# A change to a kernel

A Trainium2 kernel in raw Bass. Each change is traced through the code before it is run; then its result is given, and at the end why.

## The inputs

From the reference program:

~~~python
kernel_name = 'mk_xattn_ffn_d2_seqx_r8_34bc14'
~~~

The reference program's inputs, by name, type and shape:

~~~text
x: float32 [1, 1024, 128]
ctx_1024: float32 [1, 6404, 128]
mask_BxS2_ik0: int32 [1, 6404]
L0_xattn_Wq: float32 [128, 128]
L0_xattn_bq: float32 [128]
L0_xattn_Wk: float32 [128, 128]
L0_xattn_bk: float32 [128]
L0_xattn_Wv: float32 [128, 128]
L0_xattn_bv: float32 [128]
L0_ffn_norm_scale: float32 [128]
L0_ffn_wg: float32 [128, 16]
L0_ffn_bg: float32 [16]
L0_ffn_w1: float32 [16, 128, 256]
L0_ffn_b1: float32 [16, 256]
L0_ffn_w2: float32 [16, 128, 128]
L0_ffn_b2: float32 [16, 128]
L1_xattn_ln_l_w: float32 [128]
L1_xattn_ln_l_b: float32 [128]
L1_xattn_ln_c_w: float32 [128]
L1_xattn_ln_c_b: float32 [128]
L1_xattn_Wq: float32 [128, 1024]
L1_xattn_Wkv: float32 [128, 2048]
L1_xattn_Wo: float32 [1024, 128]
L1_xattn_bo: float32 [128]
L1_ffn_Wg: float32 [128, 8]
L1_ffn_We: float32 [8, 128, 128]
~~~

## The kernel

This version passes the check below. Parts that the changes do not touch are left out, as marked.

~~~python
import math
from contextlib import ExitStack
import concourse.bass as bass
from concourse import mybir
F32 = mybir.dt.float32
F16 = mybir.dt.float16
BF16 = mybir.dt.bfloat16
I32 = mybir.dt.int32
ALU = mybir.AluOpType
ACT = mybir.ActivationFunctionType
AX = mybir.AxisListType
P = 128
SQ = 1024
# ... lines 14 to 16 left out
KC = -(-SK // 512)
KT4 = 4 * KC
KPAD = KT4 * P
LAST = SK - (KT - 1) * P
D = 128
H = 16
W0 = 8
QUADS = H // 4
D1 = 64
VW = 2 * D1 + 1
VW0 = 2 * W0 + 1
# ... lines 28 to 39 left out
SA = 16.0
SW = 256.0
SCORE = SA * SA
# ... lines 43 to 48 left out
ENTRY_SPREAD = 0.98 * SPREAD / 2 * SCORE / W0
C_ID = 0
C_ROWSEL = C_ID + P
C_NLOW_K = C_ROWSEL + 4
C_NLOW_Q = C_NLOW_K + 1
C_ADD_K = C_NLOW_Q + 1
C_ADD_Q = C_ADD_K + 1
# ... lines 56 to 59 left out
C_N = C_VROW + 1
# ... lines 61 to 66 left out
def build(nc, x, ctx, ctx_t, mask, consts, mask_sel, w0, b0, bv0, norm_scale, wg0, bg0, ew0, b2,
          ln1, w1, wo, bo, wg1, we1, out):
    with ExitStack() as stack:
# ... lines 70 to 73 left out
        def sem(name):
            return stack.enter_context(nc.semaphore(name))
        cst = sb("cst", [P, C_N], F32)
        cn_hi = sb("cn_hi", [P, KPAD], F16)
        cn_lo = sb("cn_lo", [P, KPAD], F16)
        probs = sb("probs", [P, 2, SQ], F32)
        xres = sb("xres", [P, QT, D], F32)
        xhat = sb("xhat", [P, QT, D], F32)
        small = sb("small", [P, 1792], F32)
# ... lines 83 to 92 left out
        cT_hi = r.take(KPAD, F16)
        cT_lo = r.take(KPAD, F16)
        v0_at = r.at
        v0 = r.take(KT4 * H * (VW0 + 1), F16).rearrange("p (t h w) -> p t h w", h=H, w=VW0 + 1)
        w0_hi = r.take(2 * 512 + D, F16)
        w0_lo = r.take(2 * 512 + D, F16)
        xT_hi = r.take(SQ, F16)
        xT_lo = r.take(SQ, F16)
        msel = r.take(KC * P, F16)[0:KC, :]
        mask_rows = r.take(512, F16)[0:KC, :]
# ... lines 103 to 105 left out
        ks = r.take(QUADS * KPAD, F16).rearrange("p (g n) -> p g n", g=QUADS)
        assert r.at <= ARENA
        r = Region(arena, ks_at)
        c_raw = r.take(KT4 * D).rearrange("p (t d) -> p t d", d=D)
        cT = r.take(KPAD)
        r = Region(arena, qz_at)
        xb = r.take(2 * 512).rearrange("p (b n) -> p b n", b=2)
        yf = r.take(2 * 512).rearrange("p (b n) -> p b n", b=2)
# ... lines 114 to 118 left out
        probs0 = [probs[:, 0, :], probs[:, 1, :], r.take(SQ), r.take(SQ)]
        plow0 = [r.take(SQ, F16), r.take(SQ, F16)]
        w0f = probs[:, :, :].rearrange("p b n -> p (b n)")[:, 0:2 * 512 + D]
        kf = probs[:, :, :].rearrange("p b (c n) -> p (b c) n", n=512)
        qtmp = xhat[:, 0:4, :].rearrange("p t d -> p (t d)").bitcast(F16)
        mp = probs[:, :, :].rearrange("p b n -> p (b n)")[:, 0:KC * H * QT].rearrange(
# ... lines 125 to 133 left out
        xn = r.take(QT * D).rearrange("p (t d) -> p t d", d=D)
        gT = r.take(SQ)[0:E0, :]
        b2s = r.take(D)[0:E0, :]
        nscale = r.take(D)
        wg0s = r.take(E0)
        bg0s = r.take(E0)
        bos = r.take(D)
# ... lines 141 to 147 left out
        wos = r.take(8 * D).rearrange("p (c n) -> p c n", c=8)
        we1s = r.take(E1 * D)
        xT1 = r.take(SQ)
        bo1 = r.take(D)
# ... lines 152 to 158 left out
        probs1 = [probs[:, 0, :], probs[:, 1, :], r.take(SQ), r.take(SQ)]
# ... lines 160 to 175 left out
        b0s = r.take(2 * QUADS)
        qkcol = r.take(2 * QUADS)
# ... lines 178 to 196 left out
        bvs = r.take(D)
        ln1s = r.take(4)
        ln1c = r.take(4)
# ... lines 200 to 202 left out
        qbound = r.take(QUADS)
# ... lines 204 to 209 left out
        ident = cst[:, C_ID:C_ID + P]
        def rowsel(j):
            return cst[:, C_ROWSEL + j:C_ROWSEL + j + 1]
        S = psum("S", [P, 2, SQ], F32)
        A = psum("A", [P, 4, 512], F32)
        S4 = S[:, :, :].rearrange("p b (c n) -> p (b c) n", n=512)
        T4 = A[:, :, :]
        M4 = [S4[:, 0:2, :], S4[:, 2:4, :], T4[:, 0:2, :], T4[:, 2:4, :]]
# ... lines 218 to 220 left out
        ld_ctx_t = sem("ld_ctx_t")
# ... lines 222 to 230 left out
        dve_step = sem("dve_step")
        pool_step = sem("pool_step")
        w0_split = sem("w0_split")
        var_ready = sem("var_ready")
        std_ready = sem("std_ready")
        hat_ready = sem("hat_ready")
        hatT_ready = sem("hatT_ready")
        hatT_copied = sem("hatT_copied")
        latf_ready = sem("latf_ready")
        cT_hi_ready = sem("cT_hi_ready")
# ... lines 241 to 247 stand in the diff
        k0_hi = sem("k0_hi")
        k0_done = sem("k0_done")
        v0_psum = sem("v0_psum")
        v0_done = sem("v0_done")
        v0_hi = sem("v0_hi")
        v0_ones = sem("v0_ones")
        q0_psum = sem("q0_psum")
        q0_f = sem("q0_f")
        q0_done = sem("q0_done")
        bounds_ready = sem("bounds_ready")
# ... lines 258 to 260 left out
        mx_read = sem("mx_read")
# ... lines 262 to 308 left out
        PIECE = KPAD // 4
        block = stack.enter_context(nc.Block())
        @block.sync
        def _(sp):
            sp.dma_start(cst[:, :], consts).then_inc(ld_cst, 16)
# ... lines 314 to 325 left out
            with sp.Fori(0, E0 // EWBUF - 1) as i:
# ... lines 327 to 330 left out
            for dst, src in ((wos, wo), (we1s, we1), (bo1, bo), (wg1s, wg1)):
                sp.dma_start(dst, src).then_inc(ld_end, 16)
            sp.wait_ge(out_ready, 1)
            sp.dma_start(out.rearrange("(t p) d -> p t d", p=P), xres[:, :, :]).then_inc(stored, 16)
            sp.wait_ge(stored, 16)
        @block.gpsimd
        def _(pool):
            steps = [0]
            def step(ins):
                steps[0] += 1
# ... lines 341 to 346 stand in the diff
            step(nc.gpsimd.tensor_scalar(w1f, w1f, SW, None, ALU.mult))
            step(nc.gpsimd.tensor_copy(w1_hi, w1f))
            nc.gpsimd.tensor_tensor(w1_lo, w1f, w1_hi, ALU.subtract).then_inc(w1_split, 1)
            pool.sem_inc(proj_done, 3)
            def low(n, o, f, h):
                pool.wait_ge(proj_done, n + 3)
                pool.wait_ge(proj_read, n + 2)
                nc.gpsimd.tensor_tensor(o, f, h, ALU.subtract).then_inc(proj_done, 1)
            def slots1(h, b, c, u, first=None, last=False):
                n = h * PROJ + 3 * c + (2 if first is None else first)
                flat = proj_f.rearrange("p b n -> p (b n)")
                if u < 2:
                    k = k1[D1:P, b, bass.ds(512 * c + 256 * u, 256)]
                    low(n + u, k, proj_f[D1:P, u, :], k)
                elif u == 2 and not last:
                    v = v1[b][:, bass.ds(4 * c, 4), :]
                    low(n + 2, v[:, :, 0:D1], proj_f[:, 2, :].rearrange("p (t w) -> p t w", w=D1), v[:, :, D1:2 * D1])
                elif u == 2:
# ... lines 365 to 367 left out
                    nc.gpsimd.tensor_tensor(v[:, :, 0:D1], proj_f[:, 2, 0:2 * D1].rearrange("p (t w) -> p t w", w=D1),
                                            v[:, :, D1:2 * D1], ALU.subtract).then_inc(v1_last, 1)
                    pool.wait_ge(v1_last, h + 1)
                    v = v1[b][0:LAST, 4 * c + 2, :]
                    nc.gpsimd.tensor_tensor(v[:, 0:D1], proj_f[0:LAST, 2, 2 * D1:3 * D1], v[:, D1:2 * D1],
                                            ALU.subtract).then_inc(proj_done, 1)
                elif first is not None:
                    q = slice(first * 512, first * 512 + 512)
                    low(n + 3, q1_lo[:, b, q], flat[:, 0:512], q1_hi[:, b, q])
            def output1(h):
# ... lines 378 to 383 left out
                nc.gpsimd.tensor_tensor(acc_s, acc_f[:, :, 0:D1], acc_f[:, :, D1:2 * D1], ALU.add)\
# ... lines 385 to 387 left out
                nc.gpsimd.tensor_tensor(o1[:, :, bass.ds(D1 * h, D1)], acc_s,
                                        rec.unsqueeze(2).to_broadcast([P, QT, D1]), ALU.mult).then_inc(head_done, 1)
            def projections1(h, b, out_head=None):
# ... lines 391 to 395 left out
                with pool.Fori(2, KC - 1) as c:
# ... lines 397 to 405 left out
            with pool.Fori(1, H // 2 - 1) as pair:
# ... lines 407 to 415 left out
        def _(act):
            for dst, src, s in ((w0f, w0, ld_w0), (b0s, b0, ld_b0), (bvs, bv0, ld_b0),
                                (mask_i, mask, ld_mask), (msel_f, mask_sel, ld_mask), (cT, ctx_t, ld_ctx_t)):
                act.dma_start(dst, src).then_inc(s, 16)
            act_sqrt(act, 1, xstd, xvar)
            act.wait_ge(hatT_ready, 1)
            nc.scalar.activation(xT_hi, S[:, 0, :], ACT.Copy, scale=SA).then_inc(hatT_copied, 1)
            act.wait_ge(ld_ctx_t, 16)
            for i in range(4):
                nc.scalar.activation(cT_hi[:, i * PIECE:(i + 1) * PIECE], cT[:, i * PIECE:(i + 1) * PIECE],
                                     ACT.Copy, scale=SA).then_inc(cT_hi_ready, 1)
            act_sqrt(act, 2, cstd, cvar)
            act.sem_inc(yf_ready, 2)
# ... lines 429 to 463 stand in the diff
                    for u in range(4):
                        g = 4 * n + u
                        act.wait_ge(scores_ready[0], g + 1)
# ... lines 467 to 472 stand in the diff
            with act.Else():
                attention0(0, KC)
            act_sqrt(act, 3, xstd, xvar)
            act_sqrt(act, 4, xstd, xvar)
            act.wait_ge(hatT_ready, 2)
            nc.scalar.copy(fT, S[:, 0, :]).then_inc(hatT_copied, 1)
            act.wait_ge(gmax_done, 1)
            nc.scalar.activation(gate[:, :, :], lg[:, :, :], ACT.Exp).then_inc(gexp_done, 1)
            act.wait_ge(gateT_ready, 1)
            nc.scalar.copy(gT, S[0:E0, 0, :]).then_inc(gateT_copied, 1)
            nc.scalar.preload_act_table(ACT.Sigmoid)
            with act.Fori(0, E0 // EWBUF) as i:
                for b in range(EWBUF):
# ... lines 486 to 488 left out
                    nc.scalar.activation(fa[b % 2], S[:, 0, :], ACT.Identity, bias=ewb[:, b, 3 * P:3 * P + 1])\
                        .then_inc(a_raw, 1)
                    act.wait_ge(s_ready, e + 1)
                    nc.scalar.activation(fb[b % 2], S[:, 1, :], ACT.Identity, bias=ewb[:, b, 3 * P + 1:3 * P + 2])\
                        .then_inc(h_read, 1)
                    act.wait_ge(a_ready, e + 1)
                    nc.scalar.activation(fsig[b % 2], fa[b % 2], ACT.Sigmoid, scale=ALPHA).then_inc(sig_ready, 1)
# ... lines 496 to 498 left out
            nc.scalar.activation(probs[:, 0, :], S[:, 0, :], ACT.Identity, bias=ln1c[:, 1:2],
                                 scale=ln1c[:, 0:1]).then_inc(latf_ready, 1)
            nc.scalar.preload_act_table(ACT.Exp)
            def evacuate(n, out_hi, scale, width, at, bank, rows=P):
                act.wait_ge(proj_psum, n + 1)
                src = T4[0:rows, bank, 0:width]
                f = proj_f[0:rows, :, :].rearrange("p b n -> p (b n)")[:, at:at + width]
                nc.scalar.activation(out_hi, src if len(out_hi.shape) == 2 else src.rearrange(
                    "p (t w) -> p t w", w=D1), ACT.Copy, scale=scale).then_inc(proj_hi, 1)
                nc.scalar.activation(f, src, ACT.Copy, scale=scale).then_inc(proj_read, 1)
            def k1_slot(n, c, half, b, bank):
                act.wait_ge(proj_done, n + 3 - half)
                evacuate(n, k1[:, b, bass.ds(512 * c + 256 * half, 256)], 1.0 / SW, 256, 256 * half,
                         bank)
            def v1_slot(n, c, b, last, bank):
                act.wait_ge(proj_done, n + 1)
                if not last:
                    evacuate(n, v1[b][:, bass.ds(4 * c, 4), D1:2 * D1], 1.0 / SW, 4 * D1, 512, bank)
# ... lines 517 to 519 left out
                nc.scalar.activation(o[:, 4 * c:4 * c + 2, D1:2 * D1], T4[:, bank, 0:2 * D1].rearrange(
                    "p (t w) -> p t w", w=D1), ACT.Copy, scale=1.0 / SW)
                nc.scalar.activation(o[0:LAST, 4 * c + 2, D1:2 * D1], T4[0:LAST, bank, 2 * D1:3 * D1], ACT.Copy,
                                     scale=1.0 / SW).then_inc(proj_hi, 1)
                nc.scalar.activation(proj_f[:, 2, 0:3 * D1], T4[:, bank, 0:3 * D1], ACT.Copy,
                                     scale=1.0 / SW).then_inc(proj_read, 1)
            def q1_slot(n, half, b, bank):
                act.wait_ge(proj_done, n + 3)
                evacuate(n, q1_hi[:, b, half * 512:half * 512 + 512], 1.0 / SW, 512, 0, bank)
# ... lines 529 to 537 left out
            def exp1(g, u):
                act.wait_ge(scores_ready[1], g + 1)
                act.wait_ge(pv_done[1], g + 1)
                nc.scalar.activation(probs1[u % 4], S[:, u % 2, :], ACT.Exp, bias=shift1,
                                     scale=1.0 / (SCORE * math.sqrt(D1))).then_inc(exp_done[1], 1)
            def copy_sums(h):
                act.wait_ge(pv_done[1], (h + 1) * KT4 + 4)
                act.wait_ge(head_done, h + 1)
                for k in range(3):
                    q = slice(3 * k, min(3 * k + 3, QT))
                    w = (q.stop - q.start) * VW
                    last = nc.scalar.copy(acc_f[:, q, :], T4[:, k, 0:w].rearrange("p (q w) -> p q w", w=VW))
                last.then_inc(acc_copied, 1)
            def head1(h, hb, first_head=False, last_head=False):
                def chunk(c, first=None, last=False):
# ... lines 553 to 559 left out
                chunk(0, 0)
                chunk(1, 1)
                with act.Fori(2, KC - 1) as c:
                    chunk(c)
                chunk(KC - 1, last=True)
            act.sem_inc(exp_done[1], 2)
# ... lines 566 to 569 left out
            with act.Fori(2, KC - 1) as c:
# ... lines 571 to 578 left out
            with act.Fori(1, H // 2 - 1) as pair:
# ... lines 580 to 591 left out
            nc.scalar.activation(gate1[:, :, :], lg1[:, :, :], ACT.Exp).then_inc(gexp_done, 1)
        @block.tensor
        def _(pe):
# ... lines 595 to 605 left out
            pe.wait_ge(hatT_copied, 2)
            pe.sem_inc(tr_done, 2)
            def ctx_transposes(c, b):
                pe.wait_ge(xb_ready, c + 1)
                pe.wait_ge(yf_ready, c + 1)
                for u in range(4):
                    last = nc.tensor.transpose(S4[:, b, u * P:(u + 1) * P], xb[:, b, u * P:(u + 1) * P], ident)
                last.then_inc(tr_done, 1)
            with pe.Fori(0, KC // 2) as i:
                for b in range(2):
# ... lines 616 to 641 stand in the diff
                w = slice(g * P, (g + 1) * P)
                for half in range(2):
                    n = slice(half * 512, half * 512 + 512)
                    last = split_product(S[:, g % 2, n], w0_hi[:, w], w0_lo[:, w], xT_hi[:, n], xT_lo[:, n])
# ... lines 646 to 652 stand in the diff
            for j in range(4):
# ... lines 654 to 659 stand in the diff
                            pe.wait_ge(mx_read, (h * NC + c) * 4 + k + 1)
                            for m in range(2):
                                last = nc.tensor.matmul(M4[k][:, m, :], qz[:, h, (2 * k + m) * P:(2 * k + m + 1) * P],
                                                        ks[:, h // 4, bass.ds(512 * (C0 + c), 512)], start=True, stop=True)
                            last.then_inc(mx_psum, 1)
                for n in range(8):
                    pe.wait_ge(maxsel_ready, n + 1)
                    if n >= 4:
                        pe.wait_ge(maxT_read, n - 3)
                    for u in range(4):
                        last = nc.tensor.transpose(S4[:, n % 4, u * P:(u + 1) * P], maxsel[:, n % 2, u, :], ident)
                    last.then_inc(maxT_ready, 1)
                def scores0(g, u, quad, h, t):
                    pe.wait_ge(exp_done[0], g + 1)
                    for half in range(2):
                        last = nc.tensor.matmul(S[:, u % 2, half * 512:half * 512 + 512], ks[:, quad, bass.ds(P * t, P)],
                                                qz[:, h, half * 512:half * 512 + 512], start=True, stop=True)
                    last.then_inc(scores_ready[0], 1)
                def pv0(g, u, h, t, a):
                    pe.wait_ge(low_ready[0], g + 1)
                    for q in range(QT):
                        o = T4[:, a, q * VW0:(q + 1) * VW0]
                        nc.tensor.matmul(o, hi(probs0[u], q), v0[:, t, h, 0:VW0], start=False, stop=False,
                                         skip_group_check=True)
                        last = nc.tensor.matmul(o[:, W0:VW0], plow0[u % 2][:, q * P:(q + 1) * P], v0[:, t, h, W0:VW0],
                                                start=False, stop=False, skip_group_check=True)
# ... lines 686 to 692 stand in the diff
                def quad0(quad, last_quad):
                    for j in range(4):
                        h = quad * 4 + j
                        def chunk(c, last):
                            for u in range(4):
                                g = 4 * (h * NC + c) + u
                                t = 4 * (C0 + c) + u
                                if not last or u < 4 - AHEAD:
                                    scores0(g + AHEAD, u + AHEAD, quad, h, t + AHEAD)
                                elif j < 3 or not last_quad:
                                    scores0(g + AHEAD, u + AHEAD, quad + (j == 3), h + 1, 4 * C0 + u + AHEAD - 4)
# ... lines 704 to 706 left out
                        with pe.Fori(0, NC - 1) as c:
                            chunk(c, False)
                        chunk(NC - 1, True)
                with pe.Fori(0, QUADS - 1) as quad:
                    quad0(quad, False)
                quad0(QUADS - 1, True)
# ... lines 713 to 720 left out
            for t in range(QT):
                last = nc.tensor.matmul(T4[:, 2, t * E0:(t + 1) * E0], fT[:, t * P:(t + 1) * P], wg0s,
# ... lines 723 to 729 left out
            for t in range(QT):
                last = nc.tensor.matmul(T4[:, t // 4, (t % 4) * P:(t % 4 + 1) * P], gT[:, t * P:(t + 1) * P], b2s,
                                        start=True, stop=True)
            last.then_inc(b2_ready, 1)
            def expert_h(e, b, i):
                pe.wait_ge(ld_ew[b], 16 * i + 16)
                pe.wait_ge(h_read, e + 1)
                for ab in range(2):
                    for half in range(2):
                        n = slice(half * 512, half * 512 + 512)
# ... lines 740 to 742 left out
            def expert_y(e, b):
                pe.wait_ge(s_ready, e + 3)
                pe.wait_ge(y_added, e + 1)
                for t in range(QT):
                    last = nc.tensor.matmul(T4[:, t // 4, (t % 4) * P:(t % 4 + 1) * P], fs[:, t * P:(t + 1) * P],
# ... lines 748 to 750 left out
            with pe.Fori(0, E0 // EWBUF - 1) as i:
# ... lines 752 to 764 left out
            def free_bank(n, u, early):
# ... lines 766 to 771 left out
                return T4[:, 3 - u if early else 3, :]
            def k1_slot(h, n, c, half, early):
                bank = free_bank(n, half, early)
                k = bass.ds(512 * c + 256 * half, 256)
                split_product(bank[:, 0:256], wk1_hi[:, h, :], wk1_lo[:, h, :], cn_hi[:, k], cn_lo[:, k])\
                    .then_inc(proj_psum, 1)
            def v1_slot(h, n, c, last, early):
                bank = free_bank(n, 2, early)
                for u in range(3 if last else 4):
                    t = bass.ds(512 * c + P * u, P)
                    o = bank[:, u * D1:(u + 1) * D1]
                    nc.tensor.matmul(o, cn_hi[:, t], wv1_hi[:, h, :], start=(u == 0), stop=False, skip_group_check=True)
                    nc.tensor.matmul(o, cn_hi[:, t], wv1_lo[:, h, :], start=False, stop=False, skip_group_check=True)
                    end = nc.tensor.matmul(o, cn_lo[:, t], wv1_hi[:, h, :], start=False, stop=True,
                                           skip_group_check=True)
                end.then_inc(proj_psum, 1)
            def q1_slot(h, n, half, early):
                bank = free_bank(n, 3, early)
                k = slice(half * 512, half * 512 + 512)
# ... lines 791 to 800 left out
            def scores1(g, u, hb, t):
                pe.wait_ge(exp_done[1], g + 1)
                for half in range(2):
                    n = slice(half * 512, half * 512 + 512)
                    k = k1[:, hb, bass.ds(P * t, P)]
# ... lines 806 to 808 left out
            def pv1(g, u, hb, t, first):
                pe.wait_ge(low_ready[1], g + 1)
                for q in range(QT):
                    at = (q % 3) * VW
                    o = T4[:, q // 3, at:at + VW]
# ... lines 814 to 818 left out
            def head1(h, hb, first_head=False, last_head=False):
                def chunk(c, first=None, last=False):
# ... lines 821 to 834 left out
                chunk(0, 0)
                chunk(1, 1)
                with pe.Fori(2, KC - 1) as c:
                    chunk(c)
                chunk(KC - 1, last=True)
            pe.sem_inc(pv_done[1], 4)
# ... lines 841 to 843 left out
            with pe.Fori(2, KC - 1) as c:
# ... lines 845 to 853 left out
            with pe.Fori(1, H // 2 - 1) as pair:
# ... lines 855 to 867 left out
            for t in range(QT):
                for c in range(8):
                    last = nc.tensor.matmul(T4[:, t // 4, (t % 4) * P:(t % 4 + 1) * P], oT[:, c, t * P:(t + 1) * P],
# ... lines 871 to 874 left out
            for t in range(QT):
                last = nc.tensor.matmul(T4[:, 2, t * E1:(t + 1) * E1], xT1[:, t * P:(t + 1) * P], wg1s,
# ... lines 877 to 886 left out
        def _(dve):
            steps = [0]
            norms = [0]
            def step(ins):
                steps[0] += 1
                ins.then_inc(dve_step, 1)
                dve.wait_ge(dve_step, steps[0])
            def finish_stats(st, tmp, mean, var):
                step(nc.vector.tensor_tensor(mean, st[:, :, 1], st[:, :, 4], ALU.add))
                step(nc.vector.tensor_tensor(tmp, st[:, :, 1], st[:, :, 4], ALU.subtract))
                step(nc.vector.tensor_scalar(mean, mean, 0.5, None, ALU.mult))
                step(nc.vector.tensor_scalar(tmp, tmp, 0.5, None, ALU.mult))
                step(nc.vector.tensor_tensor(tmp, tmp, tmp, ALU.mult))
                step(nc.vector.tensor_tensor(var, st[:, :, 2], st[:, :, 5], ALU.add))
                step(nc.vector.tensor_scalar(var, var, 1.0 / D, EPS, ALU.mult, ALU.add))
                return nc.vector.tensor_tensor(var, var, tmp, ALU.add)
# ... lines 903 to 911 left out
            def layer_norm(src, dst, ready=None):
                row_stats(src)
                rsqrt_var(finish_stats(bst, stat[:, 0:QT], xmean, xvar), xstd, xrstd)
                for t in range(QT):
                    last = nc.vector.tensor_scalar(dst[:, t, :], src[:, t, :], xmean[:, t:t + 1], xrstd[:, t:t + 1],
                                                   ALU.subtract, ALU.mult)
# ... lines 918 to 925 left out
            step(nc.vector.tensor_scalar(w0f, w0f, SW, None, ALU.mult))
            step(nc.vector.tensor_copy(w0_hi, w0f))
            nc.vector.tensor_tensor(w0_lo, w0f, w0_hi, ALU.subtract).then_inc(w0_split, 1)
            dve.wait_ge(ld_mask, 32)
            nc.vector.tensor_scalar(mask_rows, mask_i, -MASKED, MASKED, ALU.mult, ALU.add)
            nc.vector.tensor_copy(msel, msel_f).then_inc(w0_split, 1)
            step(nc.vector.memset(bounds, -3.0e38))
            step(nc.vector.tensor_reduce(bounds[0:KC, 0:1], mask_rows, AX.X, ALU.max))
            dve.wait_ge(ld_b0, 32)
            dve.wait_ge(ld_cst, 16)
            nc.vector.tensor_reduce(bounds[:, 2:3], b0s[:, QUADS:2 * QUADS], AX.X, ALU.max, apply_absolute_value=True)
            for i, scale in ((0, SA / math.sqrt(W0)), (1, SA)):
                c = slice(i * QUADS, (i + 1) * QUADS)
                add = cst[:, C_ADD_Q if i == 0 else C_ADD_K:][:, 0:1]
                last = nc.vector.tensor_scalar(qkcol[:, c], b0s[:, c], scale, add, ALU.mult, ALU.add)
            step(nc.vector.tensor_scalar(ln1c, cst[:, C_LN:C_LN + 4], SA, None, ALU.mult))
            dve.wait_ge(hatT_copied, 1)
            nc.vector.scalar_tensor_tensor(out=xT_lo, in0=S[:, 0, :], scalar=SA, in1=xT_hi, op0=ALU.mult,
                                           op1=ALU.subtract).then_inc(hatT_copied, 1)
            dve.wait_ge(ld_ctx, 32)
            with dve.Fori(0, KC) as c:
                for u in range(4):
# ... lines 948 to 954 stand in the diff
                    t = 4 * c + u
# ... lines 956 to 1000 stand in the diff
                    dve.wait_ge(q0_done, g)
                step(nc.vector.tensor_copy(qtmp, probs[:, g % 2, :]))
                step(nc.vector.scalar_tensor_tensor(out=qtmp, in0=qtmp, scalar=cst[:, C_NLOW_Q:C_NLOW_Q + 1],
                                                    in1=probs[:, g % 2, :], op0=ALU.mult, op1=ALU.add))
                nc.vector.tensor_reduce(qbound[:, g:g + 1], qtmp, AX.X, ALU.max, apply_absolute_value=True)
                for j in range(4):
# ... lines 1007 to 1014 stand in the diff
            dve.wait_ge(boundsT_ready, 1)
            for j, (start, end, op) in enumerate(((0, KC - WINDOW, ALU.max), (KC - WINDOW, KC, ALU.max),
                                                  (P, 2 * P, ALU.add), (2 * P, 3 * P, ALU.max),
                                                  (3 * P, 4 * P, ALU.max))):
                last = nc.vector.tensor_reduce(decide[0:1, j:j + 1], S4[0:1, 0, start:end], AX.X, op)
            step(last)
            before, inside, weighted, bias, query, key, x_ok, y_ok = (decide[0:1, j:j + 1] for j in range(8))
            step(nc.vector.tensor_tensor(key, weighted, bias, ALU.add))
            step(nc.vector.tensor_tensor(key, key, query, ALU.mult))
            step(nc.vector.tensor_scalar(key, key, ENTRY_SPREAD / SA, None, ALU.is_lt))
            step(nc.vector.tensor_scalar(x_ok, before, MASKED / 2, None, ALU.is_lt))
            step(nc.vector.tensor_scalar(y_ok, inside, MASKED / 2, None, ALU.is_gt))
# ... lines 1027 to 1032 stand in the diff
                            dve.wait_ge(mx_psum, (h * NC + c) * 4 + k + 1)
                            nc.vector.tensor_reduce(mp[:, c, h, 2 * k:2 * k + 2], M4[k], AX.X, ALU.max)\
                                .then_inc(mx_read, 1)
                dve.wait_ge(mx_read, 4 * NC * H + 4)
                step(nc.vector.tensor_reduce(mx, mp.rearrange("p c h q -> p (h q) c"), AX.X, ALU.max))
                step(nc.vector.memset(maxsel, 0.0))
                for n in range(8):
                    g, half = n // 2, n % 2
                    if n >= 2:
                        dve.wait_ge(maxT_ready, n - 1)
                    m = mx[:, 4 * g * QT:4 * (g + 1) * QT].rearrange("p (j q) -> p q j", j=4)[:, 4 * half:4 * half + 4, :]
                    nc.vector.tensor_scalar(maxsel[:, n % 2, :, MAX_ROW::32], m, -1.0 / SCORE, SHIFT0, ALU.mult, ALU.add)\
                        .then_inc(maxsel_ready, 1)
                    dve.wait_ge(maxT_ready, n + 1)
                    for j in range(4):
                        o = qz[:, 4 * g + j, half * 512:half * 512 + 512]
                        last = nc.vector.scalar_tensor_tensor(out=o, in0=S4[:, n % 4, :], scalar=rowsel(j), in1=o,
                                                              op0=ALU.mult, op1=ALU.add)
                    last.then_inc(maxT_read, 1)
                for a in range(2):
                    nc.vector.memset(T4[:, a, 0:QT * VW0], 0.0).then_inc(acc_zero, 1)
                def low0(g, u):
                    dve.wait_ge(exp_done[0], g + 3)
                    dve.wait_ge(pv_done[0], g + 3)
                    nc.vector.tensor_tensor(plow0[u % 2], probs0[u], probs0[u].bitcast(BF16)[:, 1::2], ALU.subtract)\
                        .then_inc(low_ready[0], 1)
                def lows0(h, c):
                    for u in range(4):
                        low0(4 * (h * NC + c) + u, u)
                def output0(h, a):
                    acc = T4[:, a, 0:QT * VW0].rearrange("p (q w) -> p q w", w=VW0)
                    o = h0[:, :, bass.ds(W0 * h, W0)]
                    dve.wait_ge(pv_done[0], (h + 1) * (4 * NC) + 4)
                    dve.wait_ge(acc_read, 5 * h + 1)
                    nc.vector.tensor_scalar(rec, acc[:, :, 2 * W0], SA, None, ALU.mult).then_inc(acc_read, 1)
                    nc.vector.tensor_copy(o, acc[:, :, 0:W0]).then_inc(acc_read, 1)
                    dve.wait_ge(acc_read, 5 * h + 3)
                    nc.vector.reciprocal(rec, rec).then_inc(acc_read, 1)
                    nc.vector.tensor_tensor(o, acc[:, :, W0:2 * W0], o, ALU.add).then_inc(acc_read, 1)
                    dve.wait_ge(acc_read, 5 * h + 5)
                    nc.vector.tensor_tensor(o, o, rec.unsqueeze(2).to_broadcast([P, QT, W0]), ALU.mult).then_inc(acc_read, 1)
                    nc.vector.memset(T4[:, a, 0:QT * VW0], 0.0).then_inc(acc_zero, 1)
                def head0(h, a, last_head=False):
                    with dve.Fori(1, NC) as c:
# ... lines 1077 to 1080 left out
                dve.sem_inc(acc_read, 1)
                lows0(0, 0)
                with dve.Fori(0, H // 2 - 1) as pair:
# ... lines 1084 to 1095 left out
            step(nc.vector.tensor_tensor(xres[:, :, :], xres[:, :, :], h0[:, :, :], ALU.add))
            nc.vector.tensor_tensor(xres[:, :, :], xres[:, :, :], bvs.unsqueeze(1).to_broadcast([P, QT, D]), ALU.add)\
# ... lines 1098 to 1102 left out
            step(nc.vector.tensor_tensor(xmean, xmean, xmean, ALU.mult))
            rsqrt_var(nc.vector.tensor_tensor(xvar, xvar, xmean, ALU.add), xstd, xrstd)
            dve.wait_ge(ld_ffn0, 64)
            for t in range(QT):
                last = nc.vector.scalar_tensor_tensor(out=xn[:, t, :], in0=xhat[:, t, :], scalar=xrstd[:, t:t + 1],
                                                      in1=nscale, op0=ALU.mult, op1=ALU.mult)
            last.then_inc(hat_ready, 1)
            step(nc.vector.tensor_tensor(xres[:, :, :], xres[:, :, :], xhat[:, :, :], ALU.add))
            def ranks(src, n, rk, buf, k):
                gt = buf[:, 0:QT * n * n].rearrange("p (t e f) -> p t e f", e=n, f=n)
                eq = buf[:, QT * n * n:2 * QT * n * n].rearrange("p (t e f) -> p t e f", e=n, f=n)
                tri = cst[:, C_TRI:C_TRI + E0 * E0].rearrange("p (e f) -> p e f", e=E0)[:, 0:n, 0:n]
# ... lines 1115 to 1120 left out
                for t in range(QT):
                    last = nc.vector.tensor_tensor(eq[:, t, :, :], eq[:, t, :, :], tri, ALU.mult)
                step(last)
                step(nc.vector.tensor_tensor(gt, gt, eq, ALU.add))
                step(nc.vector.tensor_reduce(rk, gt, AX.X, ALU.add))
                step(nc.vector.tensor_scalar(rk, rk, k - 0.5, None, ALU.is_lt))
            dve.wait_ge(logits_ready, 1)
            step(nc.vector.tensor_tensor(lg[:, :, :], T4[:, 2, 0:QT * E0].rearrange("p (t e) -> p t e", e=E0),
                                         bg0s.unsqueeze(1).to_broadcast([P, QT, E0]), ALU.add))
            ranks(lg, E0, rank, fab, TOP0)
            step(nc.vector.tensor_reduce(gmax, lg[:, :, :], AX.X, ALU.max))
            nc.vector.tensor_tensor(lg[:, :, :], lg[:, :, :], gmax.unsqueeze(2).to_broadcast([P, QT, E0]),
                                    ALU.subtract).then_inc(gmax_done, 1)
            dve.wait_ge(gexp_done, 1)
            step(nc.vector.tensor_tensor(gate[:, :, :], gate[:, :, :], rank[:, :, :], ALU.mult))
            step(nc.vector.tensor_reduce(gsum, gate[:, :, :], AX.X, ALU.add))
            step(nc.vector.reciprocal(grec, gsum))
            nc.vector.tensor_tensor(gate[:, :, :], gate[:, :, :], grec.unsqueeze(2).to_broadcast([P, QT, E0]),
                                    ALU.mult).then_inc(gates_ready, 1)
            y8 = T4[:, 0:2, :].rearrange("p b (t d) -> p (b t) d", d=D)
            dve.wait_ge(b2_ready, 1)
            step(nc.vector.tensor_tensor(xres[:, :, :], xres[:, :, :], y8, ALU.add))
            dve.sem_inc(h_read, 1)
            dve.sem_inc(y_added, 1)
            dve.sem_inc(s_ready, 2)
            dve.sem_inc(glu_done, 2)
# ... lines 1147 to 1151 left out
            def expert_s(e, b):
                dve.wait_ge(sig_ready, e + 1)
                nc.vector.tensor_tensor(fsig[b], fsig[b], fa[b], ALU.mult).then_inc(glu_done, 1)
                dve.wait_ge(glu_done, e + 3)
                dve.wait_ge(b_ready, e + 1)
                nc.vector.scalar_tensor_tensor(out=fs, in0=fb[b], scalar=1.0, in1=fsig[b], op0=ALU.add, op1=ALU.mult)\
                    .then_inc(s_ready, 1)
            def expert_add(e):
                dve.wait_ge(y_ready, e + 1)
                for t in range(QT):
                    last = nc.vector.scalar_tensor_tensor(out=xres[:, t, :], in0=y8[:, t, :],
                                                          scalar=gate[:, t, bass.ds(e, 1)], in1=xres[:, t, :],
                                                          op0=ALU.mult, op1=ALU.add)
# ... lines 1165 to 1170 left out
            with dve.Fori(1, E0 // 2) as i:
# ... lines 1172 to 1190 left out
            step(nc.vector.tensor_copy(lat_hi, probs[:, 0, :]))
            nc.vector.tensor_tensor(lat_lo, probs[:, 0, :], lat_hi, ALU.subtract).then_inc(hatT_copied, 2)
            dve.sem_inc(proj_read, 1)
            dve.sem_inc(head_done, 1)
# ... lines 1195 to 1198 left out
            def low1(g, u):
                dve.wait_ge(clipped, g + 1)
                dve.wait_ge(pv_done[1], g + 3)
                nc.vector.tensor_tensor(plow1[u % 2], probs1[u], probs1[u].bitcast(BF16)[:, 1::2], ALU.subtract)\
                    .then_inc(low_ready[1], 1)
            def head1(h, first_head=False, last_head=False):
                def chunk(c, last=False):
# ... lines 1206 to 1210 left out
                chunk(0)
                if not first_head:
                    reciprocals(h - 1)
                with dve.Fori(1, KC - 1) as c:
                    chunk(c)
                chunk(KC - 1, True)
            def reciprocals(h):
                dve.wait_ge(acc_copied, h + 1)
                nc.vector.tensor_scalar(rec, acc_f[:, :, 2 * D1], SA, None, ALU.mult).then_inc(acc_rec, 1)
# ... lines 1220 to 1223 left out
            with dve.Fori(1, H - 1) as h:
# ... lines 1225 to 1229 left out
            step(nc.vector.tensor_tensor(xres[:, :, :], xres[:, :, :], y8, ALU.add))
            step(nc.vector.tensor_tensor(xres[:, :, :], xres[:, :, :], bo1.unsqueeze(1).to_broadcast([P, QT, D]),
                                         ALU.add))
            layer_norm(xres, xhat, hat_ready)
            dve.wait_ge(logits_ready, 2)
            step(nc.vector.tensor_copy(lg1[:, :, :], T4[:, 2, 0:QT * E1].rearrange("p (t e) -> p t e", e=E1)))
            step(nc.vector.tensor_reduce(gmax, lg1[:, :, :], AX.X, ALU.max))
            nc.vector.tensor_tensor(lg1[:, :, :], lg1[:, :, :], gmax.unsqueeze(2).to_broadcast([P, QT, E1]),
                                    ALU.subtract).then_inc(gmax_done, 1)
            dve.wait_ge(gexp_done, 2)
            for passes in range(2):
                step(nc.vector.tensor_reduce(gsum, gate1[:, :, :], AX.X, ALU.add))
                if passes == 1:
                    step(nc.vector.tensor_scalar(gsum, gsum, 1e-9, None, ALU.add))
                step(nc.vector.reciprocal(grec, gsum))
                step(nc.vector.tensor_tensor(gate1[:, :, :], gate1[:, :, :],
                                             grec.unsqueeze(2).to_broadcast([P, QT, E1]), ALU.mult))
                if passes == 0:
                    ranks(gate1, E1, rank1, probs[:, 0, :], TOP1)
                    step(nc.vector.tensor_tensor(gate1[:, :, :], gate1[:, :, :], rank1[:, :, :], ALU.mult))
            for t in range(QT):
                dve.wait_ge(ex1_ready, t + 1)
                for e in range(E1):
                    last = nc.vector.scalar_tensor_tensor(
                        out=xres[:, t, :], in0=S[:, t % 2, e * P:(e + 1) * P], scalar=gate1[:, t, e:e + 1],
                        in1=xres[:, t, :], op0=ALU.mult, op1=ALU.add)
# ... lines 1256 to 1260 left out
def kernel(**inputs):
# ... lines 1262 to 1266 left out
    def rows0(w):
        t = np.zeros((D, H, 4, W0), f32)
        t[:, :, 0:3, :] = w.T.reshape(D, H, 1, W0)
        return t.reshape(D, H * 32)
    def col0(b):
        t = np.zeros((H, 4, W0), f32)
        t[:, 0:3, :] = b.reshape(H, 1, W0)
        return t.reshape(QUADS, P).T
    def twice(w):
        t = np.zeros((D, H, 2, D1), f32)
# ... lines 1277 to 1281 left out
    cst = np.zeros((P, C_N), f32)
# ... lines 1283 to 1335 left out
~~~

## The check

Each version is built for the chip and then run in the instruction-level simulator with its race detector on. The run must end, and the outputs must be finite and agree with the reference within bounds. A version can fail by a data race, a semaphore race, a deadlock, NaN or inf, wrong values, a read of memory that it has not written, or a refusal by the build. The simulator fills memory that was never written with NaN and refuses most reads of bytes that still belong to an earlier tile.

## Change 1, to the kernel above

~~~diff
--- before.py
+++ after.py
@@ -241,7 +241,6 @@
         xb_ready = sem("xb_ready")
         tr_done = sem("tr_done")
         yf_ready = sem("yf_ready")
-        cn_hi_ready = sem("cn_hi_ready")
         cn_done = sem("cn_done")
         k0_psum = sem("k0_psum")
         k0_f = sem("k0_f")
@@ -341,6 +340,16 @@
                 ins.then_inc(pool_step, 1)
                 pool.wait_ge(pool_step, steps[0])
             nc.gpsimd.memset(c_raw[:, KT - 1:KT4, :], 0.0).then_inc(raw_zeroed, 1)
+            pool.sem_inc(cn_done, 2)
+            def cn_low(c, b):
+                n = bass.ds(512 * c, 512)
+                pool.wait_ge(yf_ready, c + 3)
+                pool.wait_ge(cn_done, c + 2)
+                nc.gpsimd.tensor_tensor(cn_lo[:, n], yf[:, b, :], cn_hi[:, n], ALU.subtract).then_inc(cn_done, 1)
+            with pool.Fori(0, KC // 2) as i:
+                for b in range(2):
+                    cn_low(2 * i + b, b)
+            cn_low(KC - 1, 0)
             pool.wait_ge(w0_split, 2)
             nc.gpsimd.memset(v0[:, :, :, 2 * W0:VW0], 1.0).then_inc(v0_ones, 1)
             pool.wait_ge(ld_w1, 32)
@@ -429,35 +438,35 @@
             def scaled(c, b):
                 act.wait_ge(tr_done, c + 3)
                 act.wait_ge(cn_done, c + 1)
+                nc.scalar.activation(cn_hi[:, bass.ds(512 * c, 512)], S4[:, b, :], ACT.Identity, bias=ln1c[:, 3:4],
+                                     scale=ln1c[:, 2:3])
                 nc.scalar.activation(yf[:, b, :], S4[:, b, :], ACT.Identity, bias=ln1c[:, 3:4],
                                      scale=ln1c[:, 2:3]).then_inc(yf_ready, 1)
             with act.Fori(0, KC // 2) as i:
                 for b in range(2):
                     scaled(2 * i + b, b)
             scaled(KC - 1, 0)
-            act.sem_inc(k0_f, 4)
-            with act.Fori(0, KC) as c:
-                for g in range(QUADS):
-                    act.wait_ge(k0_psum, 4 * c + g + 1)
-                    act.wait_ge(k0_done, 4 * c + g + 1)
-                    nc.scalar.activation(kf[:, g, :], S4[:, g, :], ACT.Identity, bias=qkcol[:, QUADS + g:QUADS + g + 1],
-                                         scale=1.0 / SW).then_inc(k0_f, 1)
-                for u in range(4):
-                    act.wait_ge(v0_psum, 4 * c + u + 1)
-                    nc.scalar.activation(v0[:, 4 * c + u, :, W0:2 * W0],
-                                         T4[:, u, 0:D].rearrange("p (h w) -> p h w", w=W0),
-                                         ACT.Copy, scale=1.0 / SW).then_inc(v0_hi, 1)
             for g in range(QUADS):
                 act.wait_ge(q0_psum, g + 1)
                 if g >= 2:
                     act.wait_ge(q0_done, g - 1)
-                else:
-                    act.wait_ge(k0_done, 4 * KC + 4)
                 nc.scalar.activation(probs[:, g % 2, :], S[:, g % 2, :], ACT.Identity, bias=qkcol[:, g:g + 1],
                                      scale=SA / (SA * SW * math.sqrt(W0))).then_inc(q0_f, 1)
-            nc.scalar.preload_act_table(ACT.Exp)
+            act.sem_inc(k0_f, 4)
             act.sem_inc(exp_done[0], 2)
             def attention0(C0, NC):
+                with act.Fori(0, NC) as c:
+                    for g in range(QUADS):
+                        act.wait_ge(k0_psum, 4 * c + g + 1)
+                        act.wait_ge(k0_done, 4 * c + g + 1)
+                        nc.scalar.activation(kf[:, g, :], S4[:, g, :], ACT.Identity, bias=qkcol[:, QUADS + g:QUADS + g + 1],
+                                             scale=1.0 / SW).then_inc(k0_f, 1)
+                    for u in range(4):
+                        act.wait_ge(v0_psum, 4 * c + u + 1)
+                        nc.scalar.activation(v0[:, 4 * (C0 + c) + u, :, W0:2 * W0],
+                                             T4[:, u, 0:D].rearrange("p (h w) -> p h w", w=W0),
+                                             ACT.Copy, scale=1.0 / SW).then_inc(v0_hi, 1)
+                nc.scalar.preload_act_table(ACT.Exp)
                 act.wait_ge(mx_read, 4 * NC * H + 4)
                 act.wait_ge(maxT_read, 8)
                 with act.Fori(0, NC * H) as n:
@@ -467,6 +476,7 @@
                         act.wait_ge(pv_done[0], g + 1)
                         nc.scalar.activation(probs0[u], S[:, u % 2, :], ACT.Exp, scale=1.0 / SCORE)\
                             .then_inc(exp_done[0], 1)
+            act.wait_ge(q0_done, QUADS)
             act.wait_ge(window_ready, 1)
             with act.If(act.value_load(window[0:1, :], min_val=0, max_val=1) > 0):
                 attention0(KC - WINDOW, WINDOW)
@@ -616,26 +626,7 @@
                     ctx_transposes(2 * i + b, b)
             ctx_transposes(KC - 1, 0)
             pe.wait_ge(w0_split, 2)
-            pe.wait_ge(cT_hi_ready, 5)
             pe.wait_ge(yf_ready, KC + 2)
-            with pe.Fori(0, KC) as c:
-                for g in range(QUADS):
-                    pe.wait_ge(k0_f, 4 * c + g + 1)
-                    chunk = bass.ds(512 * c, 512)
-                    w = slice(512 + g * P, 512 + (g + 1) * P)
-                    nc.tensor.matmul(S4[:, g, :], w0_hi[:, w], cT_hi[:, chunk], start=True, stop=False)
-                    nc.tensor.matmul(S4[:, g, :], w0_lo[:, w], cT_hi[:, chunk], start=False, stop=False)
-                    nc.tensor.matmul(S4[:, g, :], w0_hi[:, w], cT_lo[:, chunk], start=False, stop=False)
-                    nc.tensor.matmul(S4[:, g, :], msel[:, bass.ds(P * c, P)], mask_rows, start=False,
-                                     stop=True).then_inc(k0_psum, 1)
-                for u in range(4):
-                    pe.wait_ge(v0_done, 4 * c + u + 1)
-                    tile = bass.ds(512 * c + u * P, P)
-                    nc.tensor.matmul(T4[:, u, 0:D], cT_hi[:, tile], w0_hi[:, 1024:1024 + D], start=True, stop=False)
-                    nc.tensor.matmul(T4[:, u, 0:D], cT_hi[:, tile], w0_lo[:, 1024:1024 + D], start=False, stop=False)
-                    nc.tensor.matmul(T4[:, u, 0:D], cT_lo[:, tile], w0_hi[:, 1024:1024 + D], start=False,
-                                     stop=True).then_inc(v0_psum, 1)
-            pe.wait_ge(k0_f, 4 * KC + 4)
             for g in range(QUADS):
                 if g >= 2:
                     pe.wait_ge(q0_f, g - 1)
@@ -646,7 +637,6 @@
                 last.then_inc(q0_psum, 1)
             pe.wait_ge(q0_f, QUADS)
             pe.wait_ge(q0_done, QUADS)
-            pe.wait_ge(k0_done, 4 * KC + 4)
             def hi(p, q):
                 return p[:, q * P:(q + 1) * P].bitcast(BF16)[:, 1::2]
             pe.wait_ge(bounds_ready, 1)
@@ -654,6 +644,25 @@
                 last = nc.tensor.transpose(S4[0:1, 0, j * P:(j + 1) * P], bounds[:, j:j + 1], ident)
             last.then_inc(boundsT_ready, 1)
             def attention0(C0, NC):
+                pe.wait_ge(cT_hi_ready, 5)
+                with pe.Fori(0, NC) as c:
+                    for g in range(QUADS):
+                        pe.wait_ge(k0_f, 4 * c + g + 1)
+                        chunk = bass.ds(512 * (C0 + c), 512)
+                        w = slice(512 + g * P, 512 + (g + 1) * P)
+                        nc.tensor.matmul(S4[:, g, :], w0_hi[:, w], cT_hi[:, chunk], start=True, stop=False)
+                        nc.tensor.matmul(S4[:, g, :], w0_lo[:, w], cT_hi[:, chunk], start=False, stop=False)
+                        nc.tensor.matmul(S4[:, g, :], w0_hi[:, w], cT_lo[:, chunk], start=False, stop=False)
+                        nc.tensor.matmul(S4[:, g, :], msel[:, bass.ds(P * (C0 + c), P)], mask_rows, start=False,
+                                         stop=True).then_inc(k0_psum, 1)
+                    for u in range(4):
+                        pe.wait_ge(v0_done, 4 * c + u + 1)
+                        tile = bass.ds(512 * (C0 + c) + u * P, P)
+                        nc.tensor.matmul(T4[:, u, 0:D], cT_hi[:, tile], w0_hi[:, 1024:1024 + D], start=True, stop=False)
+                        nc.tensor.matmul(T4[:, u, 0:D], cT_hi[:, tile], w0_lo[:, 1024:1024 + D], start=False, stop=False)
+                        nc.tensor.matmul(T4[:, u, 0:D], cT_lo[:, tile], w0_hi[:, 1024:1024 + D], start=False,
+                                         stop=True).then_inc(v0_psum, 1)
+                pe.wait_ge(k0_done, 4 * NC + 4)
                 with pe.Fori(0, H) as h:
                     with pe.Fori(0, NC) as c:
                         for k in range(4):
@@ -686,7 +695,7 @@
                     last.then_inc(pv_done[0], 1)
                 pe.sem_inc(pv_done[0], 4)
                 pe.wait_ge(maxT_read, 8)
-                pe.wait_ge(v0_done, 4 * KC + 4)
+                pe.wait_ge(v0_done, 4 * NC + 4)
                 pe.wait_ge(v0_ones, 1)
                 for u in range(AHEAD):
                     scores0(u, u, 0, 0, 4 * C0 + u)
@@ -948,7 +957,6 @@
                     last = nc.vector.bn_stats(cbn[:, 4 * c + u, :], c_raw[:, 4 * c + u, :])
             step(nc.vector.memset(rec, 0.0))
             rsqrt_var(finish_stats(cbn, stat, cmean, cvar), cstd, crstd)
-            dve.sem_inc(cn_done, 2)
             def normalized(c, b):
                 dve.wait_ge(tr_done, c + 1)
                 for u in range(4):
@@ -956,45 +964,16 @@
                     last = nc.vector.tensor_scalar(xb[:, b, u * P:(u + 1) * P], c_raw[:, t, :], cmean[:, bass.ds(t, 1)],
                                                    crstd[:, bass.ds(t, 1)], ALU.subtract, ALU.mult)
                 last.then_inc(xb_ready, 1)
-            def split(c, b):
-                n = bass.ds(512 * c, 512)
-                dve.wait_ge(yf_ready, c + 3)
-                nc.vector.tensor_copy(cn_hi[:, n], yf[:, b, :]).then_inc(cn_hi_ready, 1)
-                dve.wait_ge(cn_hi_ready, c + 1)
-                nc.vector.tensor_tensor(cn_lo[:, n], yf[:, b, :], cn_hi[:, n], ALU.subtract).then_inc(cn_done, 1)
             normalized(0, 0)
             with dve.Fori(0, KC // 2) as i:
                 normalized(2 * i + 1, 1)
-                split(2 * i, 0)
                 normalized(2 * i + 2, 0)
-                split(2 * i + 1, 1)
-            split(KC - 1, 0)
-            for i in range(4):
-                n = slice(i * PIECE, (i + 1) * PIECE)
-                dve.wait_ge(cT_hi_ready, i + 1)
-                last = nc.vector.scalar_tensor_tensor(out=cT_lo[:, n], in0=cT[:, n], scalar=SA, in1=cT_hi[:, n],
-                                                      op0=ALU.mult, op1=ALU.subtract)
-            last.then_inc(cT_hi_ready, 1)
+            dve.wait_ge(ld_ctx_t, 16)
             step(nc.vector.tensor_reduce(cmax, cT, AX.X, ALU.max, apply_absolute_value=True))
             step(nc.vector.tensor_tensor(bounds[:, 1:2], wmax, cmax, ALU.mult))
-            dve.wait_ge(cT_hi_ready, 5)
             dve.sem_inc(k0_done, 4)
             dve.sem_inc(v0_done, 4)
-            with dve.Fori(0, KC) as c:
-                n = bass.ds(512 * c, 512)
-                for g in range(QUADS):
-                    dve.wait_ge(k0_f, 4 * c + g + 5)
-                    nc.vector.tensor_copy(ks[:, g, n], kf[:, g, :]).then_inc(k0_hi, 1)
-                for g in range(QUADS):
-                    dve.wait_ge(k0_hi, 4 * c + g + 1)
-                    nc.vector.scalar_tensor_tensor(out=ks[:, g, n], in0=ks[:, g, n], scalar=cst[:, C_NLOW_K:C_NLOW_K + 1],
-                                                   in1=kf[:, g, :], op0=ALU.mult, op1=ALU.add).then_inc(k0_done, 1)
-                for u in range(4):
-                    v = v0[:, 4 * c + u, :, :]
-                    dve.wait_ge(v0_hi, 4 * c + u + 1)
-                    nc.vector.scalar_tensor_tensor(out=v[:, :, 0:W0], in0=T4[:, u, 0:D].rearrange("p (h w) -> p h w", w=W0),
-                                                   scalar=1.0 / SW, in1=v[:, :, W0:2 * W0], op0=ALU.mult,
-                                                   op1=ALU.subtract).then_inc(v0_done, 1)
+            dve.wait_ge(cn_done, KC + 2)
             for g in range(QUADS):
                 dve.wait_ge(q0_f, g + 1)
                 if g:
@@ -1007,8 +986,6 @@
                     last = nc.vector.tensor_scalar(qz[:, 4 * g + j, :], qtmp, rowsel(j), None, ALU.mult)
                 last.then_inc(q0_done, 1)
             dve.wait_ge(q0_done, QUADS)
-            step(nc.vector.memset(probs[:, :, :], -3.0e38))
-            dve.sem_inc(mx_read, 4)
             step(nc.vector.tensor_reduce(decide[:, 0:1], qbound, AX.X, ALU.max))
             nc.vector.tensor_scalar(bounds[:, 3:4], decide[:, 0:1], cst[:, C_VROW:C_VROW + 1], None, ALU.mult)\
                 .then_inc(bounds_ready, 1)
@@ -1027,6 +1004,29 @@
             step(nc.vector.tensor_tensor(x_ok, x_ok, y_ok, ALU.mult))
             nc.vector.tensor_tensor(window[0:1, :], key, x_ok, ALU.mult).then_inc(window_ready, 1)
             def attention0(C0, NC):
+                dve.wait_ge(cT_hi_ready, 4)
+                n = slice(512 * C0, 512 * (C0 + NC))
+                nc.vector.scalar_tensor_tensor(out=cT_lo[:, n], in0=cT[:, n], scalar=SA, in1=cT_hi[:, n],
+                                               op0=ALU.mult, op1=ALU.subtract).then_inc(cT_hi_ready, 1)
+                dve.wait_ge(cT_hi_ready, 5)
+                with dve.Fori(0, NC) as c:
+                    n = bass.ds(512 * (C0 + c), 512)
+                    for g in range(QUADS):
+                        dve.wait_ge(k0_f, 4 * c + g + 5)
+                        nc.vector.tensor_copy(ks[:, g, n], kf[:, g, :]).then_inc(k0_hi, 1)
+                    for g in range(QUADS):
+                        dve.wait_ge(k0_hi, 4 * c + g + 1)
+                        nc.vector.scalar_tensor_tensor(out=ks[:, g, n], in0=ks[:, g, n], scalar=cst[:, C_NLOW_K:C_NLOW_K + 1],
+                                                       in1=kf[:, g, :], op0=ALU.mult, op1=ALU.add).then_inc(k0_done, 1)
+                    for u in range(4):
+                        v = v0[:, 4 * (C0 + c) + u, :, :]
+                        dve.wait_ge(v0_hi, 4 * c + u + 1)
+                        nc.vector.scalar_tensor_tensor(out=v[:, :, 0:W0], in0=T4[:, u, 0:D].rearrange("p (h w) -> p h w", w=W0),
+                                                       scalar=1.0 / SW, in1=v[:, :, W0:2 * W0], op0=ALU.mult,
+                                                       op1=ALU.subtract).then_inc(v0_done, 1)
+                dve.wait_ge(k0_done, 4 * NC + 4)
+                step(nc.vector.memset(probs[:, :, :], -3.0e38))
+                dve.sem_inc(mx_read, 4)
                 with dve.Fori(0, H) as h:
                     with dve.Fori(0, NC) as c:
                         for k in range(4):
~~~

### Trace

**Step 1. Hunks in order.**
- Semaphores: `cn_hi_ready` is deleted.
- Pool: `sem_inc(cn_done, 2)` and a `cn_low` loop are added. It reads `yf` and `cn_hi`, writes `cn_lo` and increments `cn_done`.
- ACT: `scaled` writes `cn_hi` straight from PSUM. The K/V evacuation moves into `attention0`, after the Q evacuation. The Exp preload moves too, the `k0_done` wait goes, and `wait_ge(q0_done, QUADS)` is added.
- PE: the K/V matmuls move into `attention0` with `C0`/`NC` indices. The waits on `cT_hi_ready`, `k0_f` and `k0_done` are moved or dropped, and `v0_done` now counts `NC`.
- DVE: `split` goes. `cT_lo`, the K/V splits, the `probs` memset and `sem_inc(mx_read, 4)` move into `attention0`. Waits on `ld_ctx_t` and on `cn_done` at `KC + 2` are added.

**Step 2. The yf ring across ACT, Pool and PE.** `scaled(c)` waits `cn_done >= c + 1`, and Pool credits 2.
- Trips 0 and 1 need 1 and 2, so they start on the credit.
- Trip 2 needs 3, which is `cn_low(0)` complete, so `yf[0]` is free.
- `cn_low(0)` waits `yf_ready >= 3`, and ACT credits `yf_ready` with 2, so 3 means `scaled(0)`.
- The last trip, `cn_low(KC-1)`, waits `KC + 2`, the final count, and brings `cn_done` to `KC + 2`.
- `pool.wait_ge(cn_done, c + 2)` holds after the previous `cn_low`; for c=0 the credit of 2 meets it.

Only Pool increments `cn_done` now, so no two sources compete.

**Step 3. Is cn_hi complete when Pool reads it?** Its activation has no increment; the following `yf` activation has `.then_inc(yf_ready, 1)`. The Trainium skill gives ScalarE a strict FIFO queue. Both instructions have the same shape, and the kernel uses the same form in `last.then_inc(acc_copied, 1)`. The `yf_ready` increment therefore covers the earlier write. Operands are legal: ACT reads PSUM and writes SBUF fp16, and Pool touches SBUF only. Rounding agrees with the intent, since `cn_lo` is `yf` minus the stored `cn_hi`.

**Step 4. DVE normalization without split.** `normalized(0)`, then (1, 2), (3, 4) and so on cover 0..KC-1 for odd KC, as the tail `scaled(KC - 1, 0)` also assumes. `normalized(2)` waits `tr_done >= 3`. With PE's credit of 2 that is `ctx_transposes(0)`, so `xb[0]` is free. Transposes wait `yf_ready >= c + 1`, so PSUM bank b has been read by both activations. Does anything wait in a circle? Pool's only earlier work is the `c_raw` memset, and `cn_low` needs nothing from w0. The chain DVE, PE, ACT, Pool advances.

**Step 5. qz over xb and yf.** `qz_at` is the base of `xb` and `yf`, and the Q step now comes early. The first `qz` write follows `dve.wait_ge(cn_done, KC + 2)`, so every Pool read of `yf` is done. PE reads of `xb` precede its Q matmuls, and DVE waits `q0_f >= 1`. Both halves of the overlay are ordered.

**Step 6. Q stage in S and probs.** PE starts after `yf_ready >= KC + 2`, so banks 0 and 1 have been read. The `xT_lo` read of S precedes `hatT_copied` 2. `probs` aliases `w0f`. ACT's first Q write follows `q0_psum`, which follows `w0_split >= 2`, so the removed `k0_done` wait guarded nothing needed now. For g=2, ACT waits `q0_done >= 1`, so `probs[0]` has been read; g=3 waits 2.

**Step 7. kf over probs.** `kf` aliases all of `probs`. ACT's `wait_ge(q0_done, QUADS)` stands before the If, so all DVE reads of Q are done before the first `kf` write.

**Step 8. Bank 0 between boundsT and K.** DVE reads `S4[0:1, 0, ...]` to make `decide`, and PE's first K matmul overwrites bank 0. Its `k0_f >= 1` wait is met by a credit that does not order that read. PE's own branch lines are left out. PE must read `window` to choose a branch, and `window_ready` is incremented by DVE after the reads. In the passing code the first max matmul into bank 0 also ran on an earlier credit, so the branch's ordering was already needed there. Nothing printed shows a gap.

**Step 9. K/V counts, window branch, C0=KC-WINDOW.**
- c=0: PE waits `k0_f` 1..4 (credit), ACT `k0_done` 1..4 (credit), DVE `k0_f` 5..8.
- c=1, g=0: PE waits 5, which is `kf` 0 evacuated; ACT waits `k0_done` 5, which is DVE finished with `kf[0]`.
- Last: `k0_done` ends at 4NC+4, the value PE and DVE wait for. `v0_done` ends at 4NC+4, matching the changed wait.

Semaphores count from relative c while the data uses `C0 + c` in `cT_hi`, `cT_lo`, `msel`, `ks` and `v0`. Later reads stay in that range: `ks` at `512 * (C0 + c)`, scores at t from `4 * C0`, with the prefetch wrapping to the next head's `4 * C0`. Unprojected chunks are never read.

**Step 10. cT_lo and the ks overlay.** `c_raw` plus `cT` take 8·KPAD bytes per partition, and so does `ks`, so `ks` quads 2 and 3 lie on `cT`. DVE waits `cT_hi_ready` 4 (ACT's reads), writes `cT_lo` and waits 5 before any `ks` write. PE also waits 5 and reads only the slice written. `cmax` reads `cT` after `ld_ctx_t` 16 and is closed by `step`.

**Step 11. mp, mx_read and banks.** The memset of `probs` follows `k0_done` 4NC+4, so all `kf` reads are over. Then `step` and `sem_inc(mx_read, 4)`. The V splits precede that memset on DVE, so their T4 reads are covered when PE takes `mx_read`. ACT's T4 reads are covered by `v0_hi`, which DVE waited on. Unused `mp` columns hold -3e38, so the max over KC is right for a short window.

**Step 12. Later readers.** PE's layer 1 reads of `cn_hi` follow `yf_ready >= KC + 2`. `cn_lo` reaches PE through `cn_done`, DVE and `q0_done`. The Exp preload runs in either branch before its Exp. All printed uses of `cn_hi_ready` are removed. The sync queue's gating waits are left out and cannot be checked here.

**Step 13. Weighing.** No printed fault was found. The riskiest new access is DVE's early `qz` write over `yf`, closed by `dve.wait_ge(cn_done, KC + 2)`. Next is PE's K write to bank 0, which rests on the branch's `window_ready` ordering. The forecast is a pass.

Verdict before the run: it passes the check (chance of passing: 85 in 100).

### Result

The version passed the check.

## Why change 1 passed

A near version failed with a data race:

~~~text
RaceCondition: Single-core race (core 0)
READ(small) without proper synchronization with prior op WRITE(small) which is DVE instruction #178, but this READ is only synchronized with DVE instructions through #177.
Prior Instruction I-13291 : DVE TensorReduce wait:S[dve_step]>=34 out=[dt.float32@small_set+1232:[[1792, 128], [1, 1]]] in=[dt.float16@xhat_set:[[2048, 128], [1, 1024]]] op=AluOpType.max axis=AxisListType.X apply_absolute_value=True 
Current Instruction I-13296 : DVE TensorReduce out=[dt.float32@small_set+1239:[[1792, 128], [1, 1]]] in=[dt.float32@small_set+1229:[[1792, 128], [1, 4]]] op=AluOpType.max axis=AxisListType.X  update:S[dve_step]++1
~~~

From that version to this one:

~~~diff
--- before.py
+++ after.py
@@ -986,4 +986,5 @@
                     last = nc.vector.tensor_scalar(qz[:, 4 * g + j, :], qtmp, rowsel(j), None, ALU.mult)
                 last.then_inc(q0_done, 1)
+            dve.wait_ge(q0_done, QUADS)
             step(nc.vector.tensor_reduce(decide[:, 0:1], qbound, AX.X, ALU.max))
             nc.vector.tensor_scalar(bounds[:, 3:4], decide[:, 0:1], cst[:, C_VROW:C_VROW + 1], None, ALU.mult)\
~~~

The place where the version could most easily have broken is the read of `qbound` on DVE. Each quad's `tensor_reduce(qbound[:, g:g + 1], ...)` carries no increment; the next instructions are four `qz` writes, and the last carries `.then_inc(q0_done, 1)`. The reduce into `decide[:, 0:1]` then reads all four `qbound` columns. The line that keeps it right is `dve.wait_ge(q0_done, QUADS)`: the fourth `q0_done` completes after the fourth `qbound` write on the same engine.

The near version lacks exactly that line. Its message names the pair: I-13291, the `abs` max over fp16 in `xhat` (`qtmp`), writes `small_set+1232`, and I-13296 reads four elements from `small_set+1229`, so the last column, g=3, is the unordered one. Columns 0 to 2 were covered by the `dve_step` waits of later quads.

In the kernel before the change the same wait stood there, followed by `step(nc.vector.memset(probs[:, :, :], -3.0e38))`, which the change moved away. The deciding rule is that DVE program order does not make a same-engine read-after-write safe. The VectorE page states it, measured on trn2 for a `tensor_reduce` result used as the next op's scalar operand, and adds that one intervening DVE op removed that staleness. The near pair has four ops between; its effect on a chip is not run.

The trace in hindsight. The forecast was right, but no step traced the `qbound` reduce or the wait that orders it; steps 5 to 7 pass over that stretch. Steps 2, 4, 5, 7, 9 and 10 close the rings and overlays that the change moved, and those counts hold on recount.

Step 13 calls the `qz` write over `yf` the riskiest new access; the near run shows that the `qbound` read, an older access which no step weighed, also rested on a single wait once the change had moved the memset after it.

Step 5 takes `qz_at` as the base of `qz`, whose allocation is left out. Step 8 rests on left-out branch lines and leaned on "the passing code"; the pass settles that doubt in the simulator only, as it does the sync queue in step 12.

To carry over. When a change moves a stepped instruction or shifts a block between a DVE reduction and its reader, check that a wait still covers the last iteration's unincremented write, not only the earlier ones.
